# A change to a kernel

A Trainium2 kernel in raw Bass. Each change is traced through the code before it is run; then its result is given, and at the end why.

## The inputs

From the reference program:

~~~python
kernel_name = 'mk_gnn_preln_d4_gnn_r32_cd4fd2'
~~~

The reference program's inputs, by name, type and shape:

~~~text
x: float32 [3125, 64]
src: int32 [53125]
dst: int32 [53125]
edge_attr_64: float32 [53125, 64]
edge_weight: float32 [53125]
L1_gnn_W: float32 [64, 64]
L1_gnn_b: float32 [64]
L2_gnn_W_self: float32 [64, 64]
L2_gnn_W_neigh: float32 [64, 64]
L3_gnn_msg_W1: float32 [192, 128]
L3_gnn_msg_b1: float32 [128]
L3_gnn_msg_W2: float32 [128, 64]
L3_gnn_msg_b2: float32 [64]
L3_gnn_node_W1: float32 [128, 128]
L3_gnn_node_b1: float32 [128]
L3_gnn_node_W2: float32 [128, 64]
L3_gnn_node_b2: float32 [64]
L3_gnn_ln_scale: float32 [64]
L3_gnn_ln_offset: float32 [64]
~~~

## The kernel

This version passes the check below. Parts that the changes do not touch are left out, as marked.

~~~python
from contextlib import ExitStack
import concourse.bass as bass
from concourse import mybir
F32 = mybir.dt.float32
F16 = mybir.dt.float16
BF16 = mybir.dt.bfloat16
I32 = mybir.dt.int32
ALU = mybir.AluOpType
ACT = mybir.ActivationFunctionType
AX = mybir.AxisListType
N = 3125
E = 53125
D = 64
HID = 128
P = 128
NC = -(-N // P)
NPAD = NC * P
LASTN = N - (NC - 1) * P
T = -(-E // P)
FULL = E // P
TAIL = E - FULL * P
G = 4
Q = 4
IT = T // (G * Q)
ROUNDS = -(-NC // 4)
LAST_GROUP = T // G - 1
LAST_EDGES = E - LAST_GROUP * G * P
EPS = 1e-5
W = 128
assert T == G * Q * IT
B = 16
NB = -(-N // B)
WIDE = NB * B
KB = 4
BC = P // B
LASTB = NB - (NC - 1) * BC
KC, KG = 20, 5
THR = 208
def build(nc, x, src, dst, edge_attr, edge_weight, w1, b1, w2s, w2n, mw1, mb1, mw2, mb2,
          nw1, nb1, nw2, nb2, ln_scale, ln_offset, out):
    with ExitStack() as ctx:
        def sb(name, shape, dt=F32):
            return ctx.enter_context(nc.sbuf_tensor(name, shape, dt))
        def sem(name):
            return ctx.enter_context(nc.semaphore(name))
        table = nc.dram_tensor("table", [NPAD, D], F32, kind="Internal").ap()
        pr_table = nc.dram_tensor("pr_table", [NPAD + W, HID], F32, kind="Internal").ap()
        drel_flat = nc.dram_tensor("drel_flat", [T * P], F32, kind="Internal").ap()
        A = sb("A", [P, NC, WIDE], BF16)
        a_words = A[:, :, :].rearrange("p s d -> p (s d)").bitcast(F32)
        carved = {"prep": 0, "l3": 0}
        def carve(phase, n):
            at = carved[phase]
            carved[phase] = at + n
            assert at + n <= NC * WIDE // 2
            return a_words[:, at:at + n]
# ... lines 57 to 68 left out
        first_row = sb("first_row", [1, THR], I32)
        ident = sb("ident", [P, P])
        iota_row = sb("iota_row", [P, P])
        iota_p = sb("iota_p", [P, 1])
        iota_l = sb("iota_l", [P, P], F16)
        iota_r = sb("iota_r", [P, NC * B], F16)
        block_key = sb("block_key", [P, NC * BC])
        chunk_start = sb("chunk_start", [P, NC])
        ones = sb("ones", [P, 1])
        ones_row = sb("ones_row", [1, P])
        neg_half = sb("neg_half", [P, NC])
        w1_sb = sb("w1_sb", [D, D])
        w2_cat = sb("w2_cat", [D, 2 * D])
        w2_t = sb("w2_t", [2 * D, D])
        mw1_r = sb("mw1_r", [D, HID])
        b1_bc = sb("b1_bc", [P, D])
        xs = sb("xs", [P, NC, D])
        cur = sb("cur", [P, NC, D])
        pair = sb("pair", [P, NC * 2 * D])
        acc_mem = sb("acc_mem", [P, NPAD + W])
# ... lines 89 to 92 left out
        dinv0 = sb("dinv0", [P, NC])
        dinv0sq = sb("dinv0sq", [P, NC])
        dinv1 = sb("dinv1", [P, NC])
        rdeg = sb("rdeg", [P, NC])
        idx = sb("idx", [P, Q, G], I32)
        key_r, key_l, dst_c = (pair[:, k * 4 * P:(k + 1) * 4 * P] for k in range(3))
        total = pair[:, NC * D:2 * NC * D].rearrange("p (c d) -> p c d", d=D)
        hop = pair[:, 0:NC * D].rearrange("p (c d) -> p c d", d=D)
        rows1 = pair[:, 0:Q * G * D].rearrange("p (q j d) -> p q j d", q=Q, j=G)
        onehot1 = pair[:, Q * G * D:Q * G * (D + W)].rearrange("p (q j w) -> p q j w", q=Q, j=G)
        turn1 = pair[0:D, Q * G * (D + W):Q * G * (D + W) + P]
        h_nb = pair[:, :].rearrange("p (c d) -> p c d", d=2 * D)
        hs = h_nb[:, :, 0:D]
        nb = h_nb[:, :, D:2 * D]
        acc_h = acc_mem[:, :].bitcast(BF16)
        hot_r = acc_h[:, 0:2 * KB * NC * B].rearrange("p (b k v) -> p b k v", b=2, k=KB)
        hot_l = acc_h[:, 2 * KB * NC * B:2 * KB * (NC * B + P)].rearrange("p (b k v) -> p b k v", b=2, k=KB)
        w_parts = acc_h[:, 2 * KB * (NC * B + P):2 * KB * (NC * B + P) + 4 * P * 4].rearrange("p (t v) -> p t v", v=4)
        x_parts = acc_h[:, 0:NC * 3 * D].rearrange("p (s k d) -> p s k d", k=3, d=D)
        ln_tmp = acc_mem[:, 0:NC * D].rearrange("p (c d) -> p c d", d=D)
        acc_t = acc_mem[0:D, :]
        cur_h = cur[:, :, :].rearrange("p c d -> p (c d)").bitcast(BF16)
        hot_d = cur_h[:, 0:KG * 4 * P].rearrange("p (g k v) -> p g k v", g=KG, k=4)
        chunk_dst = cur[:, :, :].rearrange("p c d -> p (c d)")[:, KG * 2 * P:KG * 2 * P + KC]
        X = carve("l3", Q * G * 2 * D).rearrange("p (q j d) -> p q j d", q=Q, j=G)
        onehot3 = carve("l3", Q * G * W).rearrange("p (q j w) -> p q j w", q=Q, j=G)
        onehot_t = carve("l3", Q * G * P).rearrange("p (q e) -> p q e", q=Q)
        drel_bc = carve("l3", Q * G * P).rearrange("p (q e) -> p q e", q=Q)
        prw = carve("l3", Q * G * HID).rearrange("p (q j h) -> p q j h", q=Q, j=G)
        x_t = carve("l3", 2 * G * P).rearrange("p (r e) -> p r e", r=2)
# ... lines 123 to 140 left out
        big = ctx.enter_context(nc.psum_tensor("big", [P, 4, 512], F32))
        seg = ctx.enter_context(nc.psum_tensor("seg", [P, 4, 512], F32))
        big_nodes = big[:, :, :].rearrange("p a b -> p (a b)")[:, 0:NC * D].rearrange("p (c d) -> p c d", d=D)
# ... lines 144 to 147 left out
        drel_stored = sem("drel_stored")
        hots_ready = [sem(f"hots_ready{b}") for b in range(2)]
        block_built = [sem(f"block_built{b}") for b in range(2)]
        block_kept = [sem(f"block_kept{b}") for b in range(2)]
        hot_d_ready = [sem(f"hot_d_ready{g}") for g in range(KG)]
        hot_d_used = [sem(f"hot_d_used{g}") for g in range(KG)]
        chunk_dst_step = sem("chunk_dst_step")
        hop_done = [sem(f"hop_done{b}") for b in range(2)]
        hop_kept = [sem(f"hop_kept{b}") for b in range(2)]
        gathered = [sem(f"gathered{q}") for q in range(Q)]
        idx_ready = [sem(f"idx_ready{q}") for q in range(Q)]
        onehot_ready = [sem(f"onehot_ready{q}") for q in range(Q)]
        seg_done = [sem(f"seg_done{q}") for q in range(Q)]
        edges_loaded = [sem(f"edges_loaded{q}") for q in range(Q)]
        drel_loaded = [sem(f"drel_loaded{q}") for q in range(Q)]
# ... lines 163 to 171 left out
        dve_chain = sem("dve_chain")
        pool_chain = sem("pool_chain")
        table_ready, table_stored = sem("table_ready"), sem("table_stored")
        rstd_in, rstd_out = sem("rstd_in"), sem("rstd_out")
        waits_carried = sem("waits_carried")
        tail_loaded = sem("tail_loaded")
        events = {}
        def ev(name):
            if name not in events:
                events[name] = sem(name)
            return events[name]
        def load_nodes(eng, row, at, n, top):
            _, v = nc.values_load_multi_w_load_instructions(
                row[0:1, bass.ds(at, n)], engines=[eng.engine], min_val=0, max_val=top,
                skip_runtime_bounds_check_because="node or tile numbers, bounded where they were made")
            return v
        block = ctx.enter_context(nc.Block())
        @block.sync
        def _(sp):
# ... lines 191 to 198 left out
            sp.dma_start(base_row[:, 0:FULL], dst[0:FULL * P].rearrange("(a t e) -> a t e", a=1, e=P)[:, :, 0],
                         allow_slow_non_contiguous=True).then_inc(ld_base, 16)
            sp.dma_start(base_row[:, FULL:T], dst[FULL * P:FULL * P + 1].rearrange("(a t) -> a t", a=1)).then_inc(ld_base, 16)
            for a, b in ((w1_sb[:, :], w1), (w2_cat[:, 0:D], w2s), (w2_cat[:, D:2 * D], w2n),
# ... lines 203 to 208 left out
            sp.wait_ge(fills, 9)
            sp.dma_start(pr_table[NPAD:NPAD + W, :], ident[:, :]).then_inc(ev("pr_stored"), 16)
            sp.wait_ge(table_ready, 1)
            sp.dma_start(table.rearrange("(c p) d -> p c d", p=P), cur[:, :, :]).then_inc(table_stored, 16)
            sp.wait_ge(ev("adjacency_over"), 1)
            for a, b in ((mw1_se[0:D, :], mw1[0:D, :]), (mw1_se[D:2 * D, :], mw1[2 * D:3 * D, :]),
# ... lines 215 to 255 left out
        def _(pool):
            pool.memset(raw_dst[:, 3 * P:4 * P], 1000000).then_inc(pads, 1)
            pool.memset(raw_src[:, 3 * P:4 * P], 0).then_inc(pads, 1)
            pool.memset(raw_w[:, 3 * P:4 * P], 0.0).then_inc(pads, 1)
            pool.memset(xs[:, NC - 1, :], 0.0).then_inc(pads, 1)
            pool.memset(ident[:, :], 0.0).then_inc(pool_chain, 1)
            pool.wait_ge(pool_chain, 1)
            pool.affine_select(out=ident[:, :], in_=ident[:, :], compare_op=ALU.not_equal, fill=1.0,
                               base=0, pattern=[[-1, P]], channel_multiplier=1).then_inc(fills, 1)
            for tile, pattern, per_partition in (
                    (iota_row[:, :], [[1, P]], 0), (iota_p[:, :], [[1, 1]], 1), (iota_l[:, :], [[1, P]], 0),
                    (iota_r[:, :], [[1, NC * B]], 0), (block_key[:, :], [[P, NC * BC]], 0), (chunk_start[:, :], [[P, NC]], 0),
                    (starts, [[B, THR]], 0)):
                pool.iota(tile, pattern, base=0, channel_multiplier=per_partition,
                          allow_small_or_imprecise_dtypes=True).then_inc(fills, 1)
            pool.memset(ones[:, :], 1.0)
            pool.memset(neg_half[:, :], -0.5)
            pool.memset(ones_row[:, :], 1.0).then_inc(fills, 1)
            def powers(k):
                pool.wait_ge(rstd_in, k)
                pool.tensor_tensor(st_b[:, :], st_a[:, :], neg_half[:, :], ALU.pow).then_inc(rstd_out, 1)
            def gathers(g, rows):
                pool.wait_ge(table_stored, 16 * (g + 1))
                with pool.Fori(0, IT) as it:
                    for q in range(Q):
                        pool.wait_ge(idx_ready[q], g * IT + it + 1)
                        pool.wait_ge(seg_done[q], 1 + g * IT + it)
                        pool.sem_inc(waits_carried, 1)
                        for j in range(G):
                            pool.indirect_dma_start(
                                out=rows[:, q, j, 0:D], out_offset=None, in_=table,
                                in_offset=bass.IndirectOffsetOnAxis(ap=idx[:, q, j:j + 1], axis=0)).then_inc(gathered[q], 16)
            pool.wait_ge(fills, 9)
            powers(1)
            pool.wait_ge(ev("keys_ready"), 1)
            pool.wait_ge(ev("ranges_ready"), 1)
            def degree_hots(c):
                first = load_nodes(pool, first_row, c * BC, 1, T)[0]
                for g in range(KG):
                    pool.wait_ge(hot_d_used[g], 1 + c)
                pool.tensor_tensor(chunk_dst, dst_c[:, bass.ds(first, KC)], chunk_start[:, bass.ds(c, 1)].broadcast_to([P, KC]),
                                   ALU.subtract).then_inc(chunk_dst_step, 1)
                pool.wait_ge(chunk_dst_step, 1 + c)
                pool.sem_inc(waits_carried, 1)
                for g in range(KG):
                    for k in range(4):
                        op = pool.tensor_scalar(hot_d[:, g, k, :], iota_row[:, :], chunk_dst[:, 4 * g + k:4 * g + k + 1], None, ALU.is_equal)
                    op.then_inc(hot_d_ready[g], 1)
            with pool.Fori(0, NC) as c:
                degree_hots(c)
            powers(2)
            powers(3)
            powers(4)
            gathers(0, rows1)
            powers(5)
            powers(6)
            gathers(1, X)
            powers(7)
        def copy_idx(act, g, it, q):
            act.wait_ge(seg_done[q], 1 + g * IT + it)
            nc.scalar.copy(idx[:, q, :], src_i[:, bass.ds(it * (Q * G) + q * G, G)]).then_inc(idx_ready[q], 1)
        @block.scalar
        def _(act):
            for free in x_t_ready + hid_ready + msg_ready + block_kept:
                act.sem_inc(free, 1)
            act.wait_ge(ev("keys_ready"), 1)
            act.wait_ge(ev("ranges_ready"), 1)
            act.wait_ge(drel_stored, 32)
            def keep_blocks(c, blocks):
                for j in range(blocks):
                    b = j % 2
                    act.wait_ge(block_built[b], c * (BC // 2) + j // 2 + 2)
                    nc.scalar.copy(A[:, :, bass.ds(c * P + j * B, B)],
                                   big[:, b, 0:NC * B].rearrange("p (s d) -> p s d", d=B)).then_inc(block_kept[b], 1)
            with act.Fori(0, NC - 1) as c:
                keep_blocks(c, BC)
            keep_blocks(NC - 1, LASTB)
            for c in range(NC):
                act.wait_ge(ev("turn1_ps"), c + 1)
                nc.scalar.copy(turn1, seg[0:D, 0, 0:P]).then_inc(ev("turn1_ready"), 1)
            with act.Fori(0, IT) as it:
                for q in range(Q):
                    copy_idx(act, 0, it, q)
            for k in range(ROUNDS):
                n = min(4, NC - 4 * k) * P
                act.wait_ge(ev("turn2_ps"), k + 1)
                if k >= 2:
                    act.wait_ge(ev("turn2_used"), k - 1)
                nc.scalar.copy(turn2_ring[:, k % 2, 0:n], seg[:, k % 2, 0:n]).then_inc(ev("turn2_ready"), 1)
            for k in range(ROUNDS):
                n = min(4, NC - 4 * k) * P
                act.wait_ge(ev("h_ps"), k + 1)
                nc.scalar.copy(h_t[:, 4 * k * P:4 * k * P + n], seg[0:D, k % 4, 0:n]).then_inc(ev("h_t"), 1)
            for k in range(ROUNDS):
                chunks = min(4, NC - 4 * k)
                act.wait_ge(ev("pr_ps"), k + 1)
                nc.scalar.copy(pr_sb[:, 4 * k:4 * k + chunks, :],
                               big[:, k % 4, 0:chunks * HID].rearrange("p (c h) -> p c h", h=HID)).then_inc(ev("pr_copied"), 1)
            act.wait_ge(ev("pr_copied"), ROUNDS)
            act.sem_inc(ev("pr_ready"), 1)
            act.wait_ge(ld_l3, 15 * 16)
            with act.Fori(0, IT) as it:
                for q in range(Q):
                    copy_idx(act, 1, it, q)
                for s in range(Q + 2):
                    if s < Q:
                        r, k = s % 2, it * 2 + s // 2
                        act.wait_ge(transposed[r], k + 1)
                        act.wait_ge(hid_done[r], 1 + k)
                        nc.scalar.copy(x_t[:, r, :], big[:, r, :]).then_inc(x_t_ready[r], 1)
                    if 1 <= s <= Q:
                        r, k = (s - 1) % 2, it * 2 + (s - 1) // 2
                        act.wait_ge(hid_done[r], k + 2)
                        act.wait_ge(msg_done[r], 1 + k)
                        nc.scalar.activation(hid_t[:, r, :], big[:, 2 + r, :], ACT.Relu, bias=mb1_sb).then_inc(hid_ready[r], 1)
                    if s >= 2:
                        q = s - 2
# ... lines 373 to 387 left out
        def _(pe):
# ... lines 389 to 402 left out
            pe.wait_ge(ld_w, 16 * 5)
            nc.tensor.transpose(banks[7][:, 0:D], w2_cat[:, :], ident[0:D, 0:D]).then_inc(ev("w2_ps"), 1)
            pe.wait_ge(ev("keys_ready"), 1)
            pe.wait_ge(ev("ranges_ready"), 1)
            def blocks_and_degrees(c, blocks):
                first = load_nodes(pe, first_row, c * BC, 1, T)[0]
                degree_groups = 0
                for j in range(blocks):
                    b = j % 2
                    use = c * (BC // 2) + j // 2
                    pe.wait_ge(hots_ready[b], use + 1)
                    pe.wait_ge(block_kept[b], use + 1)
                    for k in range(KB):
                        op = nc.tensor.matmul(big[:, b, 0:NC * B], hot_l[:, b, k, :], hot_r[:, b, k, :], start=(k == 0), stop=(k == KB - 1))
                    op.then_inc(block_built[b], 1)
                    while degree_groups < (j + 1) * KG // blocks:
                        g = degree_groups
                        pe.wait_ge(hot_d_ready[g], c + 1)
                        for k in range(4):
                            t = 4 * g + k
                            op = nc.tensor.matmul(seg[:, 0, bass.ds(c * 4, 4)], hot_d[:, g, k, :], w_parts[:, bass.ds(first + t, 1), :],
                                                  start=(t == 0), stop=(t == KC - 1))
                        op.then_inc(hot_d_used[g], 1)
                        degree_groups += 1
            with pe.Fori(0, NC - 1) as c:
                blocks_and_degrees(c, BC)
            blocks_and_degrees(NC - 1, LASTB)
            for b in range(2):
                pe.wait_ge(block_kept[b], 1 + NB // 2)
            pe.sem_inc(ev("degrees_ps"), 1)
            def dense_sums(n):
                pe.wait_ge(ev("parts_ready"), n + 1)
                def chunk(c, b, use, wide=P):
                    pe.wait_ge(hop_kept[b], use)
                    for s in range(NC):
                        at = c * P
                        op = nc.tensor.matmul(seg[0:wide, 2 + b, 0:3 * D], A[:, s, bass.ds(at, wide)], x_parts[:, s, :, :],
                                              start=(s == 0), stop=(s == NC - 1))
                    op.then_inc(hop_done[b], 1)
                with pe.Fori(0, NC // 2) as i:
                    for b in range(2):
                        chunk(2 * i + b, b, 1 + n * (NC // 2 + 1 - b) + i)
                chunk(NC - 1, 0, 1 + n * (NC // 2 + 1) + NC // 2, wide=LASTB * B)
            for n in range(3):
                dense_sums(n)
            pe.wait_ge(ev("conv1_in"), 1)
            for c in range(NC):
                nc.tensor.transpose(seg[0:D, 0, 0:P], cur[:, c, :], ident[:, :]).then_inc(ev("turn1_ps"), 1)
                pe.wait_ge(ev("turn1_ready"), c + 1)
                nc.tensor.matmul(big_nodes[:, c, :], turn1, w1_sb[:, :], start=(c % 8 == 0), stop=True,
                                 skip_group_check=True).then_inc(ev("turn1_used"), 1)
                pe.wait_ge(ev("turn1_used"), c + 1)
            with pe.Fori(0, IT) as it:
# ... lines 456 to 544 left out
            for k in range(ROUNDS + 1):
                if k < ROUNDS:
# ... lines 547 to 550 left out
                    nc.tensor.matmul(seg[:, k % 4, 0:n], nw1_h, h_t[:, cols], start=True, stop=False)
                    nc.tensor.matmul(seg[:, k % 4, 0:n], nw1_a, acc_t[:, cols], start=False, stop=True).then_inc(ev("y1_ps"), 1)
                if k >= 1:
                    pe.wait_ge(ev("y1_ready"), k)
                    for c in range(4 * k - 4, min(4 * k, NC)):
                        op = nc.tensor.matmul(big_nodes[:, c, :], y1_t[:, (k - 1) % 2, (c % 4) * P:(c % 4 + 1) * P], nw2_sb,
                                              start=True, stop=True)
                    op.then_inc(ev("y1_used"), 1)
        @block.vector
        def _(dve):
            dve.sem_inc(acc_step, Q * G)
            for free in hop_kept:
                dve.sem_inc(free, 1)
            links = [0]
            pows = [0]
            def link(op):
                links[0] += 1
                op.then_inc(dve_chain, 1)
                dve.wait_ge(dve_chain, links[0])
            def per_node(v):
                return v[:, :].rearrange("p (c a) -> p c a", a=1).broadcast_to([P, NC, D])
            def per_feature(v):
                return v.rearrange("p (a d) -> p a d", a=1).broadcast_to([P, NC, D])
            def invsqrt():
                pows[0] += 1
                dve.wait_ge(rstd_out, pows[0])
            def normalize(dst_, src_, tmp=ln_tmp):
                link(dve.tensor_reduce(st_a[:, :], src_, AX.X, ALU.add))
                link(dve.tensor_scalar(st_c[:, :], st_a[:, :], 1.0 / D, None, ALU.mult))
                link(dve.tensor_tensor(dst_, src_, per_node(st_c), ALU.subtract))
                link(dve.tensor_tensor(tmp, dst_, dst_, ALU.mult))
                link(dve.tensor_reduce(st_c[:, :], tmp, AX.X, ALU.add))
                dve.tensor_scalar(st_a[:, :], st_c[:, :], 1.0 / D, EPS, ALU.mult, ALU.add).then_inc(rstd_in, 1)
                invsqrt()
                link(dve.tensor_tensor(dst_, dst_, per_node(st_b), ALU.mult))
            def pre_ln(h):
                normalize(h, xs[:, :, :])
                link(dve.tensor_scalar(h, h, 0.0, None, ALU.max))
            def split(value, parts, rest):
                link(dve.tensor_copy(parts(0), value))
                link(dve.tensor_tensor(rest, value, parts(0), ALU.subtract))
                link(dve.tensor_copy(parts(1), rest))
                link(dve.tensor_tensor(rest, rest, parts(1), ALU.subtract))
                link(dve.tensor_copy(parts(2), rest))
            def edge_pass(n, onehot, weighted=False, l3=False):
                with dve.Fori(0, IT) as it:
                    for q in range(Q):
# ... lines 598 to 607 left out
                        if l3:
                            dve.wait_ge(drel_loaded[q], (it + 1) * 16)
                            dve.tensor_scalar(onehot_t[:, q, :], drel_bc[:, q, :], iota_p[:, 0:1], None, ALU.is_equal).then_inc(onehot_t_ready[q], 1)
                    for q in range(Q):
                        base = it * (Q * G) + q * G
                        bank = q % 2 if l3 else q
                        nodes = load_nodes(dve, base_row, base, G, N - 1)
                        dve.wait_ge(seg_done[q], 2 + n * IT + it)
                        for j in range(G):
                            dve.wait_ge(acc_step, Q * G + n * T + base + j)
                            window = acc_t[:, bass.ds(nodes[j], W)]
                            dve.tensor_tensor(window, window, seg[0:D, bank, j * W:(j + 1) * W], ALU.add).then_inc(acc_step, 1)
            def dense_sums(n, out_):
                def chunk(c, b, use, wide=P):
                    dve.wait_ge(hop_done[b], use)
                    dve.tensor_reduce(out_[0:wide, bass.ds(c, 1), :], seg[0:wide, 2 + b, 0:3 * D].rearrange("p (a k d) -> p a d k", a=1, k=3),
                                      AX.X, ALU.add).then_inc(hop_kept[b], 1)
                with dve.Fori(0, NC // 2) as i:
                    for b in range(2):
                        chunk(2 * i + b, b, 1 + n * (NC // 2 + 1 - b) + i)
                chunk(NC - 1, 0, 1 + n * (NC // 2 + 1) + NC // 2, wide=LASTB * B)
                dve.wait_ge(hop_kept[0], 1 + (n + 1) * (NC // 2 + 1))
                dve.wait_ge(hop_kept[1], 1 + (n + 1) * (NC // 2))
            dve.wait_ge(ld_edges, 9 * 16)
            dve.wait_ge(fills, 9)
            dve.tensor_scalar(dst_hi, raw_dst, 4, 7, ALU.logical_shift_right, ALU.logical_shift_left)
            dve.tensor_scalar(dst_lo, raw_dst, B - 1, None, ALU.bitwise_and)
            dve.tensor_scalar(src_hi, raw_src, 7, 4, ALU.logical_shift_right, ALU.logical_shift_left)
            link(dve.tensor_scalar(src_lo, raw_src, P - 1, None, ALU.bitwise_and))
            link(dve.tensor_copy(dst_t, raw_dst))
            dve.sem_inc(ev("dst_t_ready"), 1)
            dve.tensor_tensor(key_r_t, src_hi, dst_lo, ALU.add).then_inc(ev("key_r_t_ready"), 1)
            dve.tensor_tensor(key_l_t, src_lo, dst_hi, ALU.add).then_inc(ev("key_l_t_ready"), 1)
            dve.tensor_tensor(drel_t.rearrange("p (c e) -> p c e", e=P), raw_dst.rearrange("p (c e) -> p c e", e=P),
                              raw_dst.rearrange("p (c e) -> p c e", e=P)[:, :, 0:1].broadcast_to([P, 4, P]), ALU.subtract).then_inc(ev("drel_t_ready"), 1)
            dve.tensor_copy(src_t, raw_src).then_inc(ev("src_t_ready"), 1)
            for c in range(4):
# ... lines 645 to 647 left out
            for b, t in enumerate((dst_c, key_r, key_l, drel[:, :], src_i[:, :], wcol[:, :])):
                link(dve.tensor_copy(t, banks[b]))
            link(dve.memset(w_parts, 1.0))
            split(wcol[:, :], lambda k: w_parts[:, :, 1 + k], w_res)
            dve.wait_ge(ev("w2_ps"), 1)
            link(dve.tensor_copy(w2_t[:, :], banks[7][:, 0:D]))
            dve.sem_inc(ev("keys_ready"), 3)
            dve.wait_ge(ev("counts_ps"), 1)
            link(dve.tensor_scalar(first_row[:, :], banks[6][0:1, 0:THR], 1.0, 0.0, ALU.subtract, ALU.max))
            dve.sem_inc(ev("ranges_ready"), 3)
            dve.wait_ge(ld_x, 32)
            dve.wait_ge(ld_base, 32)
            normalize(total, xs[:, :, :], tmp=scratch)
            link(dve.tensor_scalar(total, total, 0.0, None, ALU.max))
            def block_hots(c, blocks):
                firsts = load_nodes(dve, first_row, c * BC, blocks, T)
                for j in range(blocks):
                    b = j % 2
                    dve.wait_ge(block_built[b], c * (BC // 2) + j // 2 + 1)
                    for k in range(KB):
                        t = firsts[j] + k
                        dve.tensor_scalar(hot_r[:, b, k, :], iota_r[:, :], key_r[:, bass.ds(t, 1)], None, ALU.is_equal)
                        op = dve.tensor_scalar(hot_l[:, b, k, :], iota_l[:, :], block_key[:, bass.ds(c * BC + j, 1)],
                                               key_l[:, bass.ds(t, 1)], ALU.add, ALU.is_equal)
                    op.then_inc(hots_ready[b], 1)
            with dve.Fori(0, NC - 1) as c:
                block_hots(c, BC)
            block_hots(NC - 1, LASTB)
            dve.wait_ge(ev("degrees_ps"), 1)
            for g in range(KG):
                dve.wait_ge(hot_d_used[g], 1 + NC)
            link(dve.tensor_copy(deg[:, :, :], seg[:, 0, 0:4 * NC].rearrange("p (c a) -> p c a", a=4)))
            link(dve.tensor_scalar(rdeg[:, :], deg[:, :, 0], 1.0, None, ALU.max))
            dve.tensor_copy(st_a[:, :], rdeg[:, :]).then_inc(rstd_in, 1)
            link(dve.tensor_scalar(st_c[:, :], deg[:, :, 0], 0.0, None, ALU.is_gt))
            invsqrt()
# ... lines 684 to 688 left out
            link(dve.tensor_scalar(dinv1[:, :], deg[:, :, 1], 0.0, None, ALU.is_gt))
            link(dve.tensor_tensor(st_c[:, :], deg[:, :, 1], dinv1[:, :], ALU.mult))
            link(dve.tensor_tensor(st_c[:, :], st_c[:, :], dinv1[:, :], ALU.subtract))
            dve.tensor_scalar(st_a[:, :], st_c[:, :], 1.0, None, ALU.add).then_inc(rstd_in, 1)
            invsqrt()
            link(dve.tensor_tensor(dinv1[:, :], dinv1[:, :], st_b[:, :], ALU.mult))
            def split_features(value, rest):
                split(value, lambda k: x_parts[:, :, k, :], rest)
                dve.sem_inc(ev("parts_ready"), 1)
            link(dve.memset(hop[:, NC - 1, :], 0.0))
            link(dve.tensor_tensor(cur[:, :, :], total, per_node(dinv0), ALU.mult))
            for n in range(3):
                split_features(cur[:, :, :], hop)
                dense_sums(n, hop)
                link(dve.tensor_tensor(cur[:, :, :], hop, per_node(dinv0), ALU.mult))
                link(dve.tensor_tensor(total, total, cur[:, :, :], ALU.add))
                if n < 2:
                    link(dve.tensor_tensor(cur[:, :, :], hop, per_node(dinv0sq), ALU.mult))
            link(dve.tensor_scalar(total, total, 0.25, None, ALU.mult))
            link(dve.tensor_tensor(xs[:, :, :], xs[:, :, :], total, ALU.add))
            pre_ln(cur[:, :, :])
            link(dve.tensor_tensor(cur[:, :, :], cur[:, :, :], per_node(dinv1), ALU.mult))
            link(dve.memset(acc_t, 0.0))
            dve.sem_inc(table_ready, 1)
            dve.sem_inc(ev("conv1_in"), 1)
            edge_pass(0, onehot1, weighted=True)
            dve.wait_ge(ev("conv1_out"), 1)
            link(dve.tensor_tensor(hop, big_nodes, per_node(dinv1), ALU.mult))
            link(dve.tensor_tensor(hop, hop, per_feature(b1_bc[:, :]), ALU.add))
            link(dve.scalar_tensor_tensor(xs[:, :, :], hop, 0.0, xs[:, :, :], ALU.max, ALU.add))
            pre_ln(hs)
            dve.wait_ge(table_stored, 16)
            split_features(hs, cur[:, :, :])
            link(dve.memset(cur[:, NC - 1, :], 0.0))
            dense_sums(3, cur)
            link(dve.tensor_tensor(nb, cur[:, :, :], per_node(rdeg), ALU.mult))
            dve.sem_inc(ev("nb_ready"), 1)
            dve.wait_ge(ev("turn2_used"), ROUNDS)
            link(dve.tensor_tensor(xs[:, :, :], xs[:, :, :], big_nodes, ALU.add))
            dve.sem_inc(ev("adjacency_over"), 1)
            pre_ln(hs)
            link(dve.memset(acc_t, 0.0))
# ... lines 731 to 733 left out
            edge_pass(1, onehot3, l3=True)
            dve.wait_ge(ev("y1_used"), ROUNDS)
            dve.wait_ge(ld_l3, 15 * 16)
            link(dve.tensor_tensor(nb, big_nodes, per_feature(nb2_bc), ALU.add))
# ... lines 738 to 740 left out
            link(dve.tensor_tensor(hs, hs, cur[:, :, :], ALU.add))
            dve.tensor_tensor(xs[:, :, :], xs[:, :, :], hs, ALU.add).then_inc(ev("out_ready"), 1)
_INS = ['x', 'src', 'dst', 'edge_attr_64', 'edge_weight', 'L1_gnn_W', 'L1_gnn_b', 'L2_gnn_W_self', 'L2_gnn_W_neigh',
        'L3_gnn_msg_W1', 'L3_gnn_msg_b1', 'L3_gnn_msg_W2', 'L3_gnn_msg_b2', 'L3_gnn_node_W1', 'L3_gnn_node_b1',
        'L3_gnn_node_W2', 'L3_gnn_node_b2', 'L3_gnn_ln_scale', 'L3_gnn_ln_offset']
_OUTS = [((N, D), 'float32')]
def kernel(**inputs):
# ... lines 748 to 753 left out
    for name in _INS:
        a = _np.ascontiguousarray(inputs[name])
        arrays[f"in_{name}_dram"] = a
        args.append(nc.dram_tensor(f"in_{name}_dram", a.shape, _mybir.dt.from_np(a.dtype), kind="ExternalInput").ap())
    for i, (shape, dtype) in enumerate(_OUTS):
        dt = _mybir.dt.from_np(_np.dtype(dtype))
        args.append(nc.dram_tensor(f"out_{i}_dram", shape, dt, kind="ExternalOutput").ap())
# ... lines 761 to 765 left out
~~~

## The check

Each version is built for the chip and then run in the instruction-level simulator with its race detector on. The run must end, and the outputs must be finite and agree with the reference within bounds. A version can fail by a data race, a semaphore race, a deadlock, NaN or inf, wrong values, a read of memory that it has not written, or a refusal by the build. The simulator fills memory that was never written with NaN and refuses most reads of bytes that still belong to an earlier tile.

## Change 1, to the kernel above

~~~diff
--- before.py
+++ after.py
@@ -35,6 +35,7 @@
 BC = P // B
 LASTB = NB - (NC - 1) * BC
 KC, KG = 20, 5
+LOW = 2048.0
 THR = 208
 def build(nc, x, src, dst, edge_attr, edge_weight, w1, b1, w2s, w2n, mw1, mb1, mw2, mb2,
           nw1, nb1, nw2, nb2, ln_scale, ln_offset, out):
@@ -46,7 +47,7 @@
         table = nc.dram_tensor("table", [NPAD, D], F32, kind="Internal").ap()
         pr_table = nc.dram_tensor("pr_table", [NPAD + W, HID], F32, kind="Internal").ap()
         drel_flat = nc.dram_tensor("drel_flat", [T * P], F32, kind="Internal").ap()
-        A = sb("A", [P, NC, WIDE], BF16)
+        A = sb("A", [P, NC, WIDE], F16)
         a_words = A[:, :, :].rearrange("p s d -> p (s d)").bitcast(F32)
         carved = {"prep": 0, "l3": 0}
         def carve(phase, n):
@@ -77,6 +78,7 @@
         ones = sb("ones", [P, 1])
         ones_row = sb("ones_row", [1, P])
         neg_half = sb("neg_half", [P, NC])
+        join = sb("join", [P, D])
         w1_sb = sb("w1_sb", [D, D])
         w2_cat = sb("w2_cat", [D, 2 * D])
         w2_t = sb("w2_t", [2 * D, D])
@@ -104,16 +106,17 @@
         h_nb = pair[:, :].rearrange("p (c d) -> p c d", d=2 * D)
         hs = h_nb[:, :, 0:D]
         nb = h_nb[:, :, D:2 * D]
-        acc_h = acc_mem[:, :].bitcast(BF16)
+        acc_h = acc_mem[:, :].bitcast(F16)
         hot_r = acc_h[:, 0:2 * KB * NC * B].rearrange("p (b k v) -> p b k v", b=2, k=KB)
         hot_l = acc_h[:, 2 * KB * NC * B:2 * KB * (NC * B + P)].rearrange("p (b k v) -> p b k v", b=2, k=KB)
-        w_parts = acc_h[:, 2 * KB * (NC * B + P):2 * KB * (NC * B + P) + 4 * P * 4].rearrange("p (t v) -> p t v", v=4)
-        x_parts = acc_h[:, 0:NC * 3 * D].rearrange("p (s k d) -> p s k d", k=3, d=D)
+        w_parts = acc_mem[:, :].bitcast(BF16)[:, 2 * KB * (NC * B + P):2 * KB * (NC * B + P) + 4 * P * 4].rearrange("p (t v) -> p t v", v=4)
+        half = NC * 2 * D
+        x_parts = [m.bitcast(F16)[:, 0:half].rearrange("p (s k d) -> p s k d", k=2, d=D)
+                   for m in (acc_mem[:, 0:half // 2], pair[:, 0:half // 2])]
+        sums_t = acc_mem[:, half // 2:half // 2 + 2 * 4 * P].rearrange("p (r e) -> p r e", r=2)
         ln_tmp = acc_mem[:, 0:NC * D].rearrange("p (c d) -> p c d", d=D)
         acc_t = acc_mem[0:D, :]
-        cur_h = cur[:, :, :].rearrange("p c d -> p (c d)").bitcast(BF16)
-        hot_d = cur_h[:, 0:KG * 4 * P].rearrange("p (g k v) -> p g k v", g=KG, k=4)
-        chunk_dst = cur[:, :, :].rearrange("p c d -> p (c d)")[:, KG * 2 * P:KG * 2 * P + KC]
+        hot_d = cur[:, :, :].rearrange("p c d -> p (c d)").bitcast(F16)[:, 0:KG * 4 * P].rearrange("p (g k v) -> p g k v", g=KG, k=4)
         X = carve("l3", Q * G * 2 * D).rearrange("p (q j d) -> p q j d", q=Q, j=G)
         onehot3 = carve("l3", Q * G * W).rearrange("p (q j w) -> p q j w", q=Q, j=G)
         onehot_t = carve("l3", Q * G * P).rearrange("p (q e) -> p q e", q=Q)
@@ -151,9 +154,6 @@
         block_kept = [sem(f"block_kept{b}") for b in range(2)]
         hot_d_ready = [sem(f"hot_d_ready{g}") for g in range(KG)]
         hot_d_used = [sem(f"hot_d_used{g}") for g in range(KG)]
-        chunk_dst_step = sem("chunk_dst_step")
-        hop_done = [sem(f"hop_done{b}") for b in range(2)]
-        hop_kept = [sem(f"hop_kept{b}") for b in range(2)]
         gathered = [sem(f"gathered{q}") for q in range(Q)]
         idx_ready = [sem(f"idx_ready{q}") for q in range(Q)]
         onehot_ready = [sem(f"onehot_ready{q}") for q in range(Q)]
@@ -180,6 +180,8 @@
             if name not in events:
                 events[name] = sem(name)
             return events[name]
+        def round_nodes(n, k):
+            return big[:, (n * ROUNDS + k) % 4, 0:4 * D].rearrange("p (c d) -> p c d", d=D)
         def load_nodes(eng, row, at, n, top):
             _, v = nc.values_load_multi_w_load_instructions(
                 row[0:1, bass.ds(at, n)], engines=[eng.engine], min_val=0, max_val=top,
@@ -287,22 +289,6 @@
                                 in_offset=bass.IndirectOffsetOnAxis(ap=idx[:, q, j:j + 1], axis=0)).then_inc(gathered[q], 16)
             pool.wait_ge(fills, 9)
             powers(1)
-            pool.wait_ge(ev("keys_ready"), 1)
-            pool.wait_ge(ev("ranges_ready"), 1)
-            def degree_hots(c):
-                first = load_nodes(pool, first_row, c * BC, 1, T)[0]
-                for g in range(KG):
-                    pool.wait_ge(hot_d_used[g], 1 + c)
-                pool.tensor_tensor(chunk_dst, dst_c[:, bass.ds(first, KC)], chunk_start[:, bass.ds(c, 1)].broadcast_to([P, KC]),
-                                   ALU.subtract).then_inc(chunk_dst_step, 1)
-                pool.wait_ge(chunk_dst_step, 1 + c)
-                pool.sem_inc(waits_carried, 1)
-                for g in range(KG):
-                    for k in range(4):
-                        op = pool.tensor_scalar(hot_d[:, g, k, :], iota_row[:, :], chunk_dst[:, 4 * g + k:4 * g + k + 1], None, ALU.is_equal)
-                    op.then_inc(hot_d_ready[g], 1)
-            with pool.Fori(0, NC) as c:
-                degree_hots(c)
             powers(2)
             powers(3)
             powers(4)
@@ -330,12 +316,22 @@
             with act.Fori(0, NC - 1) as c:
                 keep_blocks(c, BC)
             keep_blocks(NC - 1, LASTB)
+            def copy_sums(n):
+                for k in range(ROUNDS):
+                    cols = min(4 * P, WIDE - 4 * k * P)
+                    act.wait_ge(ev("sums_ps"), n * ROUNDS + k + 1)
+                    if n * ROUNDS + k >= 2:
+                        act.wait_ge(ev("sums_nodes"), n * ROUNDS + k - 1)
+                    nc.scalar.copy(sums_t[:, k % 2, 0:cols], seg[:, 2 + k % 2, 0:cols]).then_inc(ev("sums_t"), 1)
+            for n in range(3):
+                copy_sums(n)
             for c in range(NC):
                 act.wait_ge(ev("turn1_ps"), c + 1)
                 nc.scalar.copy(turn1, seg[0:D, 0, 0:P]).then_inc(ev("turn1_ready"), 1)
             with act.Fori(0, IT) as it:
                 for q in range(Q):
                     copy_idx(act, 0, it, q)
+            copy_sums(3)
             for k in range(ROUNDS):
                 n = min(4, NC - 4 * k) * P
                 act.wait_ge(ev("turn2_ps"), k + 1)
@@ -431,18 +427,28 @@
                 pe.wait_ge(block_kept[b], 1 + NB // 2)
             pe.sem_inc(ev("degrees_ps"), 1)
             def dense_sums(n):
-                pe.wait_ge(ev("parts_ready"), n + 1)
-                def chunk(c, b, use, wide=P):
-                    pe.wait_ge(hop_kept[b], use)
+                parts = x_parts[n % 2 if n < 3 else 0]
+                pe.wait_ge(ev("parts_ready"), [1, 1 + ROUNDS, 1 + 2 * ROUNDS, 2 + 2 * ROUNDS][n])
+                def turn_round(k):
+                    pe.wait_ge(ev("sums_t"), n * ROUNDS + k + 1)
+                    if n * ROUNDS + k >= 4:
+                        pe.wait_ge(ev("sums_read"), n * ROUNDS + k - 3)
+                    for c in range(4 * k, min(4 * k + 4, NC)):
+                        wide = min(P, WIDE - c * P)
+                        op = nc.tensor.matmul(round_nodes(n, k)[0:wide, c % 4, :], sums_t[:, k % 2, (c % 4) * P:(c % 4) * P + wide], join[:, :],
+                                              start=True, stop=True)
+                    op.then_inc(ev("sums_nodes"), 1)
+                for k in range(ROUNDS):
+                    cols = min(4 * P, WIDE - 4 * k * P)
+                    if n * ROUNDS + k >= 2:
+                        pe.wait_ge(ev("sums_t"), n * ROUNDS + k - 1)
                     for s in range(NC):
-                        at = c * P
-                        op = nc.tensor.matmul(seg[0:wide, 2 + b, 0:3 * D], A[:, s, bass.ds(at, wide)], x_parts[:, s, :, :],
+                        op = nc.tensor.matmul(seg[:, 2 + k % 2, 0:cols], parts[:, s, :, :], A[:, s, 4 * k * P:4 * k * P + cols],
                                               start=(s == 0), stop=(s == NC - 1))
-                    op.then_inc(hop_done[b], 1)
-                with pe.Fori(0, NC // 2) as i:
-                    for b in range(2):
-                        chunk(2 * i + b, b, 1 + n * (NC // 2 + 1 - b) + i)
-                chunk(NC - 1, 0, 1 + n * (NC // 2 + 1) + NC // 2, wide=LASTB * B)
+                    op.then_inc(ev("sums_ps"), 1)
+                    if k:
+                        turn_round(k - 1)
+                turn_round(ROUNDS - 1)
             for n in range(3):
                 dense_sums(n)
             pe.wait_ge(ev("conv1_in"), 1)
@@ -559,8 +565,6 @@
         @block.vector
         def _(dve):
             dve.sem_inc(acc_step, Q * G)
-            for free in hop_kept:
-                dve.sem_inc(free, 1)
             links = [0]
             pows = [0]
             def link(op):
@@ -617,19 +621,10 @@
                             dve.wait_ge(acc_step, Q * G + n * T + base + j)
                             window = acc_t[:, bass.ds(nodes[j], W)]
                             dve.tensor_tensor(window, window, seg[0:D, bank, j * W:(j + 1) * W], ALU.add).then_inc(acc_step, 1)
-            def dense_sums(n, out_):
-                def chunk(c, b, use, wide=P):
-                    dve.wait_ge(hop_done[b], use)
-                    dve.tensor_reduce(out_[0:wide, bass.ds(c, 1), :], seg[0:wide, 2 + b, 0:3 * D].rearrange("p (a k d) -> p a d k", a=1, k=3),
-                                      AX.X, ALU.add).then_inc(hop_kept[b], 1)
-                with dve.Fori(0, NC // 2) as i:
-                    for b in range(2):
-                        chunk(2 * i + b, b, 1 + n * (NC // 2 + 1 - b) + i)
-                chunk(NC - 1, 0, 1 + n * (NC // 2 + 1) + NC // 2, wide=LASTB * B)
-                dve.wait_ge(hop_kept[0], 1 + (n + 1) * (NC // 2 + 1))
-                dve.wait_ge(hop_kept[1], 1 + (n + 1) * (NC // 2))
             dve.wait_ge(ld_edges, 9 * 16)
             dve.wait_ge(fills, 9)
+            link(dve.tensor_copy(join[0:D, :], ident[0:D, 0:D]))
+            link(dve.tensor_scalar(join[D:2 * D, :], ident[D:2 * D, D:2 * D], 1.0 / LOW, None, ALU.mult))
             dve.tensor_scalar(dst_hi, raw_dst, 4, 7, ALU.logical_shift_right, ALU.logical_shift_left)
             dve.tensor_scalar(dst_lo, raw_dst, B - 1, None, ALU.bitwise_and)
             dve.tensor_scalar(src_hi, raw_src, 7, 4, ALU.logical_shift_right, ALU.logical_shift_left)
@@ -651,16 +646,17 @@
             split(wcol[:, :], lambda k: w_parts[:, :, 1 + k], w_res)
             dve.wait_ge(ev("w2_ps"), 1)
             link(dve.tensor_copy(w2_t[:, :], banks[7][:, 0:D]))
-            dve.sem_inc(ev("keys_ready"), 3)
+            dve.sem_inc(ev("keys_ready"), 1)
             dve.wait_ge(ev("counts_ps"), 1)
             link(dve.tensor_scalar(first_row[:, :], banks[6][0:1, 0:THR], 1.0, 0.0, ALU.subtract, ALU.max))
-            dve.sem_inc(ev("ranges_ready"), 3)
+            dve.sem_inc(ev("ranges_ready"), 1)
             dve.wait_ge(ld_x, 32)
             dve.wait_ge(ld_base, 32)
             normalize(total, xs[:, :, :], tmp=scratch)
             link(dve.tensor_scalar(total, total, 0.0, None, ALU.max))
             def block_hots(c, blocks):
                 firsts = load_nodes(dve, first_row, c * BC, blocks, T)
+                groups = 0
                 for j in range(blocks):
                     b = j % 2
                     dve.wait_ge(block_built[b], c * (BC // 2) + j // 2 + 1)
@@ -670,6 +666,14 @@
                         op = dve.tensor_scalar(hot_l[:, b, k, :], iota_l[:, :], block_key[:, bass.ds(c * BC + j, 1)],
                                                key_l[:, bass.ds(t, 1)], ALU.add, ALU.is_equal)
                     op.then_inc(hots_ready[b], 1)
+                    while groups < (j + 1) * KG // blocks:
+                        dve.wait_ge(hot_d_used[groups], 1 + c)
+                        for k in range(4):
+                            t = firsts[0] + 4 * groups + k
+                            op = dve.tensor_scalar(hot_d[:, groups, k, :], iota_l[:, :], chunk_start[:, bass.ds(c, 1)],
+                                                   dst_c[:, bass.ds(t, 1)], ALU.add, ALU.is_equal)
+                        op.then_inc(hot_d_ready[groups], 1)
+                        groups += 1
             with dve.Fori(0, NC - 1) as c:
                 block_hots(c, BC)
             block_hots(NC - 1, LASTB)
@@ -692,18 +696,33 @@
             dve.tensor_scalar(st_a[:, :], st_c[:, :], 1.0, None, ALU.add).then_inc(rstd_in, 1)
             invsqrt()
             link(dve.tensor_tensor(dinv1[:, :], dinv1[:, :], st_b[:, :], ALU.mult))
-            def split_features(value, rest):
-                split(value, lambda k: x_parts[:, :, k, :], rest)
-                dve.sem_inc(ev("parts_ready"), 1)
-            link(dve.memset(hop[:, NC - 1, :], 0.0))
+            def split_features(buf, value, rest, cols=slice(0, NC)):
+                parts = x_parts[buf]
+                link(dve.tensor_copy(parts[:, cols, 0, :], value))
+                link(dve.tensor_tensor(rest, value, parts[:, cols, 0, :], ALU.subtract))
+                link(dve.tensor_scalar(parts[:, cols, 1, :], rest, LOW, None, ALU.mult))
             link(dve.tensor_tensor(cur[:, :, :], total, per_node(dinv0), ALU.mult))
+            split_features(0, cur[:, :, :], hop)
+            dve.sem_inc(ev("parts_ready"), 1)
             for n in range(3):
-                split_features(cur[:, :, :], hop)
-                dense_sums(n, hop)
-                link(dve.tensor_tensor(cur[:, :, :], hop, per_node(dinv0), ALU.mult))
-                link(dve.tensor_tensor(total, total, cur[:, :, :], ALU.add))
-                if n < 2:
-                    link(dve.tensor_tensor(cur[:, :, :], hop, per_node(dinv0sq), ALU.mult))
+                for k in range(ROUNDS):
+                    cols = slice(4 * k, min(4 * k + 4, NC))
+                    rows = slice(0, LASTB * B if k == ROUNDS - 1 else P)
+                    wide = cols.stop - cols.start
+                    sums = round_nodes(n, k)[rows, 0:wide, :]
+                    dve.wait_ge(ev("sums_nodes"), n * ROUNDS + k + 1)
+                    link(dve.tensor_tensor(cur[rows, cols, :], sums, per_node(dinv0)[rows, cols, :], ALU.mult))
+                    link(dve.tensor_tensor(total[rows, cols, :], total[rows, cols, :], cur[rows, cols, :], ALU.add))
+                    if n < 2:
+                        parts = x_parts[(n + 1) % 2]
+                        link(dve.tensor_tensor(cur[rows, cols, :], sums, per_node(dinv0sq)[rows, cols, :], ALU.mult))
+                        dve.sem_inc(ev("sums_read"), 1)
+                        link(dve.tensor_copy(parts[rows, cols, 0, :], cur[rows, cols, :]))
+                        link(dve.tensor_tensor(cur[rows, cols, :], cur[rows, cols, :], parts[rows, cols, 0, :], ALU.subtract))
+                        link(dve.tensor_scalar(parts[rows, cols, 1, :], cur[rows, cols, :], LOW, None, ALU.mult))
+                        dve.sem_inc(ev("parts_ready"), 1)
+                    else:
+                        dve.sem_inc(ev("sums_read"), 1)
             link(dve.tensor_scalar(total, total, 0.25, None, ALU.mult))
             link(dve.tensor_tensor(xs[:, :, :], xs[:, :, :], total, ALU.add))
             pre_ln(cur[:, :, :])
@@ -718,10 +737,16 @@
             link(dve.scalar_tensor_tensor(xs[:, :, :], hop, 0.0, xs[:, :, :], ALU.max, ALU.add))
             pre_ln(hs)
             dve.wait_ge(table_stored, 16)
-            split_features(hs, cur[:, :, :])
-            link(dve.memset(cur[:, NC - 1, :], 0.0))
-            dense_sums(3, cur)
-            link(dve.tensor_tensor(nb, cur[:, :, :], per_node(rdeg), ALU.mult))
+            split_features(0, hs, cur[:, :, :])
+            dve.sem_inc(ev("parts_ready"), 1)
+            link(dve.memset(nb[:, NC - 1, :], 0.0))
+            for k in range(ROUNDS):
+                cols = slice(4 * k, min(4 * k + 4, NC))
+                rows = slice(0, LASTB * B if k == ROUNDS - 1 else P)
+                dve.wait_ge(ev("sums_nodes"), 3 * ROUNDS + k + 1)
+                link(dve.tensor_tensor(nb[rows, cols, :], round_nodes(3, k)[rows, 0:cols.stop - cols.start, :],
+                                       per_node(rdeg)[rows, cols, :], ALU.mult))
+                dve.sem_inc(ev("sums_read"), 1)
             dve.sem_inc(ev("nb_ready"), 1)
             dve.wait_ge(ev("turn2_used"), ROUNDS)
             link(dve.tensor_tensor(xs[:, :, :], xs[:, :, :], big_nodes, ALU.add))
~~~

### Trace

1. Hunks in order.
- `LOW = 2048.0`; `A` and `acc_h` become F16; new tile `join` [128, 64].
- `w_parts` stays BF16 through its own bitcast; `x_parts` becomes two F16 buffers (in `acc_mem` and in `pair`); `sums_t` is new in `acc_mem`; `hot_d` becomes F16; `chunk_dst` goes.
- Semaphores `chunk_dst_step`, `hop_done`, `hop_kept` go; `round_nodes(n, k)` names `big` bank `(n*ROUNDS+k)%4`.
- Pool loses `degree_hots`; ACT gains `copy_sums` (`sums_ps`, `sums_nodes`, `sums_t`).
- PE `dense_sums`: `seg` banks `2 + k%2`, then `turn_round` into `big`.
- DVE: fills `join`, builds `hot_d`, increments `keys_ready`/`ranges_ready` by 1, reads rounds, increments `sums_read`, `parts_ready`.

2. Constants. NC = 25, NPAD = 3200, NB = 196, WIDE = 3136, BC = 8, LASTB = 196 − 192 = 4, ROUNDS = 7, half = 3200. Round 6 has cols = 3136 − 3072 = 64, one chunk, rows 0:64.

3. Bytes per partition. `x_parts[0]`: `acc_mem` words 0:1600. `sums_t`: words 1600:2624, inside 3328. `x_parts[1]`: `pair` words 0:1600, the same as `hop`; `total` is 1600:3200, disjoint. `w_parts`: half-words 4224:6272, words 2112:3136, overlapping `sums_t`; its last PE read precedes the `hot_d_used` wait on DVE, which precedes `parts_ready`, `sums_ps` and so the first ACT write. `join` adds 256 B; a total cannot be formed, since allocations are left out.

4. `join`. Written after `dve.wait_ge(fills, 9)`, which covers `ident`. Both writes are linked and come before `keys_ready`, which PE waits on. Rows 64:128 read and write from partition 64 on both sides. The product is hi + lo/2048, matching the `LOW` multiply.

5. `keys_ready`/`ranges_ready` now rise by 1. All printed waits are `wait_ge(..., 1)`, and they do not consume, so PE and ACT both pass.

6. `hot_d` on DVE. `iota_l + chunk_start[c] == dst_c[t]` equals the old `iota == dst − start`; the Trainium skill (VectorE: DVE Perf Modes) gives fp32 internal compute, so sums up to 3199 are exact. Both pointer scalars are F32. Group schedule is the same expression on both engines: for 8 blocks, groups fall at j = 1, 3, 4, 6, 7; for 4 blocks at j = 0, 1, 2, 3, 3. DVE waits `hot_d_used[g] >= 1 + c`, the wait Pool had; the later `1 + NC` wait implies a seed of 1, whose line is left out. Cycle? At (c, j) DVE needs PE's group g of chunk c−1, and PE needs DVE's group at the same (c, j), issued right after `hots_ready`. No cycle. `first_row`, `dst_c` and `chunk_start` are written earlier under DVE links or `fills`.

7. Operand types of the degree matmul. The unchanged line is `matmul(seg[:, 0, ...], hot_d[:, g, k, :], w_parts[...])`. Before, both operands were BF16. Now `hot_d` is `.bitcast(F16)` while `w_parts` is `.bitcast(BF16)`: an fp16 stationary operand with a bf16 moving operand. The Trainium skill does not say whether the two may differ. This stays open: a refusal would come at build time. The other new matmuls are matched: `hot_l`/`hot_r` F16, `parts`/`A` F16, `sums_t`/`join` F32. The stationary `parts[:, s, :, :]` is 128 contiguous columns; the moving operand has at most 512 columns, one bank.

8. `parts_ready`. Increments: 1, then 7 in n = 0 (to 8), 7 in n = 1 (to 15), none in n = 2, 1 for layer 2 (16). PE waits 1, 8, 15, 16. They match, with a single incrementing engine. Is `x_parts[0]` rewritten in n = 1 while PE reads it for n = 0? The write waits `sums_nodes >= 8`, raised by a matmul after all n = 0 matmuls; the Trainium skill (PSUM — Partial Sum Buffer) says matmuls complete in program order. Closed.

9. Are all partitions of `x_parts[1]` written? In round 6 only `parts[0:64, 24, ...]` is written, yet PE reads `parts[:, 24, :, :]` on 128 partitions for n = 1. Chunk 24 is `pair` words 1536:1600. `split_features(0, cur, hop)` wrote `hop` on all partitions, chunk 24 being the same words, so the bytes are written. On partitions 64:128 they hold fp32 `rest = value − hi`, read as fp16 pairs. These are padded nodes 3136..3199: `xs[:, 24, :]` is memset to 0, so the normalised value is 0 × EPS^−0.5 = 0, `cur` = 0 × `dinv0` and `rest` = 0. A zero word reads as fp16 zero; `dinv0` is partly formed in lines left out, gated by `is_gt`. The sign bit of −0 gives −0, harmless. No NaN pattern meets the zero rows of `A`. For n = 2, `x_parts[0]` rows 64:128 keep the first split's zeros.

10. `seg` banks and `sums_t` slots use `k % 2`, the waits use m = 7n + k. At n = 1, k = 0 (m = 7): bank 2, last used at m = 6. PE waits only `sums_t >= 6`, but `turn_round(6)` of n = 0 already waited `sums_t >= 7` on the same queue. Closed by that wait. At k = 1 (m = 8), bank 3 was last used at m = 5; `sums_t >= 7` covers it.

11. ACT side at m = 7: writes slot 0, last read by `turn_round(6)` of n = 0, which raises `sums_nodes` to 7. ACT waits only `sums_nodes >= 6`. But it also waits `sums_ps >= 8`, raised by a matmul issued after that turn matmul, and matmuls complete in order. Covered on the chip; whether the detector credits PE order for a read is the risk. The chain also exists through DVE: `sums_nodes >= 7`, then `parts_ready` 8, then PE, then `sums_ps` 8. The same holds at m = 14 via `parts_ready` 15, and at m = 21 via 16. Explicitly closed. ACT's own earlier write of the slot is on that chain too.

12. `big` banks. Bank m % 4 is reused at m + 4 after `sums_read >= m − 3` in the later index; at m = 4 that is 1, the read of m = 0. `sem_inc` follows a linked read. Four `start=True` matmuls per bank write disjoint columns without accumulation. First use follows `block_kept` waits. At n = 3, `big` was read as `big_nodes` before `parts_ready` 16. Afterwards `nb_ready` follows the last read. Deadlock at m = 4: DVE needs `sums_nodes >= 1`, long since raised.

13. Layer 2. `ln_tmp` (words 0:1600) is finished before `split_features(0, hs, ...)`. `nb[:, 24, :]` is memset before rows 0:64 are written. `acc_t` overlaps `sums_t`; its reads precede `conv1_out`. ACT's `copy_sums(3)` sits between the index loop and `turn2`; the PE call of `dense_sums(3)` is in lines left out.

14. Precision. hi has 11 bits, the scaled remainder 11 more; normalised values are far below 65504, and counts in `A` are small integers exact in fp16.

15. Weighing. No race, deadlock or unwritten read follows from the printed lines. The riskiest new access is PE's read of `x_parts[1]` rows 64:128, closed by the full-width `rest` write in `split_features(0, cur[:, :, :], hop)`. The open point is the F16/BF16 pair of step 7, which would be met first, as a build refusal, but no stated rule supports it. The forecast is a pass, with that refusal as the main alternative.

Verdict before the run: it passes the check (chance of passing: 62 in 100).

### Result

The version passed the check.

## Why change 1 passed

A near version failed with a data race:

~~~text
PsumBankConflict: PSUM bank conflict (core 0): PE WRITE(big) and the earlier DVE READ(big) both use PSUM bank 0, partitions 0-31, and nothing orders them: the earlier instruction is DVE instruction #2126 and engine PE is only synchronized with DVE instructions through #2123.
Prior Instruction I-4187 : DVE TensorTensor wait:S[dve_chain]>=43 out=[dt.float32@cur_set:[[1600, 128], [1, 256]]] in=[dt.float32@big_set:[[2048, 128], [1, 256]], dt.float32@dinv0sq_set:[[25, 128], [1, 4], [0, 64]]] op=AluOpType.mult  update:S[dve_chain]++1
[cut]
~~~

From that version to this one:

~~~diff
--- before.py
+++ after.py
@@ -181,4 +181,6 @@
                 events[name] = sem(name)
             return events[name]
+        def round_nodes(n, k):
+            return big[:, (n * ROUNDS + k) % 4, 0:4 * D].rearrange("p (c d) -> p c d", d=D)
         def load_nodes(eng, row, at, n, top):
             _, v = nc.values_load_multi_w_load_instructions(
@@ -430,7 +432,9 @@
                 def turn_round(k):
                     pe.wait_ge(ev("sums_t"), n * ROUNDS + k + 1)
+                    if n * ROUNDS + k >= 4:
+                        pe.wait_ge(ev("sums_read"), n * ROUNDS + k - 3)
                     for c in range(4 * k, min(4 * k + 4, NC)):
                         wide = min(P, WIDE - c * P)
-                        op = nc.tensor.matmul(big_nodes[0:wide, c, :], sums_t[:, k % 2, (c % 4) * P:(c % 4) * P + wide], join[:, :],
+                        op = nc.tensor.matmul(round_nodes(n, k)[0:wide, c % 4, :], sums_t[:, k % 2, (c % 4) * P:(c % 4) * P + wide], join[:, :],
                                               start=True, stop=True)
                     op.then_inc(ev("sums_nodes"), 1)
@@ -706,5 +710,5 @@
                     rows = slice(0, LASTB * B if k == ROUNDS - 1 else P)
                     wide = cols.stop - cols.start
-                    sums = big_nodes[rows, cols, :]
+                    sums = round_nodes(n, k)[rows, 0:wide, :]
                     dve.wait_ge(ev("sums_nodes"), n * ROUNDS + k + 1)
                     link(dve.tensor_tensor(cur[rows, cols, :], sums, per_node(dinv0)[rows, cols, :], ALU.mult))
@@ -713,8 +717,11 @@
                         parts = x_parts[(n + 1) % 2]
                         link(dve.tensor_tensor(cur[rows, cols, :], sums, per_node(dinv0sq)[rows, cols, :], ALU.mult))
+                        dve.sem_inc(ev("sums_read"), 1)
                         link(dve.tensor_copy(parts[rows, cols, 0, :], cur[rows, cols, :]))
                         link(dve.tensor_tensor(cur[rows, cols, :], cur[rows, cols, :], parts[rows, cols, 0, :], ALU.subtract))
                         link(dve.tensor_scalar(parts[rows, cols, 1, :], cur[rows, cols, :], LOW, None, ALU.mult))
                         dve.sem_inc(ev("parts_ready"), 1)
+                    else:
+                        dve.sem_inc(ev("sums_read"), 1)
             link(dve.tensor_scalar(total, total, 0.25, None, ALU.mult))
             link(dve.tensor_tensor(xs[:, :, :], xs[:, :, :], total, ALU.add))
@@ -738,5 +745,7 @@
                 rows = slice(0, LASTB * B if k == ROUNDS - 1 else P)
                 dve.wait_ge(ev("sums_nodes"), 3 * ROUNDS + k + 1)
-                link(dve.tensor_tensor(nb[rows, cols, :], big_nodes[rows, cols, :], per_node(rdeg)[rows, cols, :], ALU.mult))
+                link(dve.tensor_tensor(nb[rows, cols, :], round_nodes(3, k)[rows, 0:cols.stop - cols.start, :],
+                                       per_node(rdeg)[rows, cols, :], ALU.mult))
+                dve.sem_inc(ev("sums_read"), 1)
             dve.sem_inc(ev("nb_ready"), 1)
             dve.wait_ge(ev("turn2_used"), ROUNDS)
~~~

The riskiest place is the hand-over of `big` between `turn_round` on PE and the DVE reads of `sums`. The deciding rule is in the Trainium skill (PSUM — Partial Sum Buffer): two engines must not touch one bank and quadrant at once, even at different addresses. The message enforces the same rule.

The near version wrote `big_nodes[0:wide, c, :]`. A chunk is 64 fp32 and a bank holds 512, so rounds 0 and 1 (chunks 0–3 and 4–7) share bank 0. The message names a DVE read of 256 columns of `big` multiplied by `dinv0sq`, likely round 0. The PE write is not printed; it is likely round 1's `turn_round`. That round waited only on `sums_t`, which comes from ACT, so PE was ordered only "through #2123", not through #2126.

The passing version uses `round_nodes`, bank `(n * ROUNDS + k) % 4`, so neighbouring rounds use different banks. A bank returns four rounds later, behind `pe.wait_ge(ev("sums_read"), n * ROUNDS + k - 3)`. At round index 4 that value is 1, raised after round 0's linked `dinv0sq` read.

The F16 `hot_d` against BF16 `w_parts` matmul stands in the passing version. It built and matched in the simulator; on the chip it is not run.

The trace in hindsight. Step 12 decided it, closing bank reuse with `sums_read`; step 15 named a lesser risk as the riskiest. Step 10: "PE waits only `sums_t >= 6`" is false; `dense_sums(1)` also waits `parts_ready` for 8 first. The conclusion stands.

The result settles step 7's mixed-dtype doubt for build and simulator only, and shows that the detector accepted step 11's ordering. Steps 6 (the seed of `hot_d_used`), 9 (`dinv0`) and 13 (PE's `dense_sums(3)`, `conv1_out`) rested on left-out lines. Step 14 assumed value ranges.

To carry over. When a change makes PE write PSUM round by round while VectorE reads earlier rounds, compute each round's bank from its column offset. Check that any PE write into a bank and quadrant is ordered after the last VectorE read there, as here by a wait on a semaphore raised after that read, even when the columns are disjoint.
